# A change to a kernel

A Trainium2 kernel in raw Bass. Each change is traced through the code before it is run; then its result is given, and at the end why.

## The inputs

The reference program's inputs, by name, type and shape:

~~~text
x: float32 [4, 256, 256]
ctx_1024: float32 [4, 256, 128]
g_xattn: float32 [1]
g_ffn: float32 [1]
L0_xattn_in_proj_w: float32 [256, 128]
L0_xattn_conv_w: float32 [256, 4]
L0_xattn_conv_b: float32 [256]
L0_xattn_x_proj_w: float32 [40, 256]
L0_xattn_dt_proj_w: float32 [256, 8]
L0_xattn_dt_proj_b: float32 [256]
L0_xattn_A_log: float32 [256, 16]
L0_xattn_D: float32 [256]
L0_ffn_gate_w: float32 [256, 8]
L0_ffn_gate_b: float32 [8]
L0_ffn_expert_w: float32 [8, 256, 256]
L0_ffn_expert_b: float32 [8, 256]
~~~

## The kernel

This version passes the check below. Parts that the changes do not touch are left out, as marked.

~~~python
from contextlib import ExitStack
import concourse.bass as bass
from concourse import mybir
F32 = mybir.dt.float32
BF16 = mybir.dt.bfloat16
U32 = mybir.dt.uint32
ALU = mybir.AluOpType
ACT = mybir.ActivationFunctionType
P = 128
NB = 4
L = 256
DC = 4
DI = 256
DM = 128
NS = 16
DR = 8
NE = 8
H = DI // P
STRIP = 32
NJ = P // STRIP
GC = P // NS
NK = STRIP // GC
SB = H * NK
STEPS = NB * SB
NT = L // P
XD = DR + 2 * P
BANK = 512
JB = BANK // L
NU = NJ // JB
PARTS = 3
EPS = 1e-5
RESET = 1.0e30
A_LEAST = 1e-27
PAIR = 2
UNITS = NT * NE
WORK = 2
PE_AHEAD = 2
ACT_AHEAD = 2
DA_RING = 4
DU_RING = 3
RING = 7
DIRECT = 2
SUM_LAG = 2
COLS = {}
_at = 0
for _name, _n in (("conv_w", H * DC), ("conv_b", H), ("dt_b", H), ("a_log", H * NK * NJ), ("d", H), ("g", 2),
                  ("gate_b", NE), ("gate_w", 2 * NE), ("iota", NE), ("power", NB * H)):
    COLS[_name] = slice(_at, _at + _n)
    _at += _n
NCOLS = _at
FIRST = (("dt_lo", 0), ("b_rep", 0), ("dt0", 0), ("dt1", 0), ("c_rep", 0), ("dt_lo", 1), ("b_rep", 1))
PREPARE = (("dt_lo", -26), ("b_rep", -25), ("c_rep", -24), ("dt0", -22), ("dt1", -22), ("soft", -20), ("delta", -19),
           ("high", -18), ("rest", -17), ("mid", -12), ("low", -9))
PREPARE_1 = (("c_rep", 0), ("dt0", 0), ("dt1", 0), ("soft", 0), ("delta", 3), ("high", 4), ("rest", 5), ("mid", 7),
             ("low", 8))
Z_AT = (("z_exp", 6), ("z", 13))
FINISH = (("gate", 3), ("yt", 4), ("residual", 4), ("normalize", 6), ("xt", 7), ("logits", 9), ("choose", 9))
UNITS_FROM = 10
UNITS_IN = 13
FINISH_LAG = 4
AHEAD = (("yt", 3), ("residual", 1), ("normalize", 2), ("xt", 0), ("logits", 1), ("choose", 1))
def bank_of(b, unit):
    return NU * SB * (b + 1) + UNITS_FROM + unit * UNITS_IN // UNITS
def summed_late(b, tile):
    return bank_of(b, tile * NE + NE - 1) + FINISH_LAG >= NU * STEPS
def extra(b, unit):
    tile, e = divmod(unit, NE)
    late = summed_late(b, tile)
    return {NE // 2 - 1: [("fold_late" if late else "fold", b, tile)],
            NE - 1: [("combine" if late else "sum", b, tile)]}.get(e, [])
def schedule():
    banks = NU * SB
    last = NB * banks
    at = [[] for _ in range(last + 1)]
    for b in range(NB):
        for name, bank in Z_AT:
            at[banks * b + bank].append((name, b))
    for b in range(1, NB):
        for name, bank in PREPARE_1 if b == 1 else PREPARE:
            at[(0 if b == 1 else banks * b) + bank].append((name, b))
    left = []
    for b in range(NB - 1):
        for name, bank in FINISH:
            at[banks * (b + 1) + bank].append((name, b))
        for unit in range(UNITS):
            here = [("expert", b, unit)] + extra(b, unit)
            bank = bank_of(b, unit)
            if bank < last:
                at[bank] += here
            else:
                left += here
        for tile in range(NT):
            if not summed_late(b, tile):
                at[bank_of(b, tile * NE + NE - 1) + FINISH_LAG].append(("finish", b, tile))
    b = NB - 1
    tail = at[last]
    tail.append(("gate", b))
    for name, ahead in AHEAD:
        tail += left[:ahead] + [(name, b)]
        left = left[ahead:]
    tail += left
    for unit in range(UNITS):
        tail += [("expert", b, unit)] + extra(b, unit)
    return at
SCHEDULE = schedule()
def flamingo_block(nc, ctxt, inpt, xpt, dtwt, vecs, ident_in, pick_in, gather_in, direct_in, x_in, ew_in, eb_in, out):
    es = ExitStack()
    with es:
        def sb(name, shape, dt=F32):
            return es.enter_context(nc.sbuf_tensor(name, shape, dt))
        def pb(name, shape):
            return es.enter_context(nc.psum_tensor(name, shape, F32))
        def sem(name):
            return es.enter_context(nc.semaphore(name))
        turn = nc.dram_tensor("turn", (NB, PARTS, 2, H, P, L), BF16).ap()
        ctx = sb("ctx", [P, NB * L])
        w_in = sb("w_in", [P, DI])
        w_xp = sb("w_xp", [P, H, XD])
        w_dt = sb("w_dt", [DR, DI])
        vec = sb("vec", [P, NCOLS])
        ident = sb("ident", [P, P])
        spread = sb("spread", [PARTS * STRIP, NK, P], BF16)
        gather = sb("gather", [P, NK, STRIP])
        direct = sb("direct", [P, DIRECT, NJ, P])
        xs = sb("xs", [P, NB, H, L])
        ew = sb("ew", [P, 2, NE * DI])
# ... lines 127 to 161 left out
        skip = sb("skip", [P, H, P])
        x1 = sb("x1", [P, NB, NT, DI])
        stats2 = sb("stats2", [P, NB, NT, 6])
        moments2 = sb("moments2", [P, NB, NT, 2])
        var_eps2 = sb("var_eps2", [P, NB, NT])
        rstd2 = sb("rstd2", [P, NB, NT])
        mean_rstd2 = sb("mean_rstd2", [P, NB, NT])
        bias2 = sb("bias2", [P, NB, NT])
        xn = sb("xn", [P, NT, DI])
        xnt = sb("xnt", [P, NB, NT, 2, P])
        logits = sb("logits", [P, NT, NE])
        top = sb("top", [P, NT, 8])
        top_at = sb("top_at", [P, NT, 8], U32)
        top_f = sb("top_f", [P, NT, 2])
        mask0 = sb("mask0", [P, NT, NE])
        mask1 = sb("mask1", [P, NT, NE])
        mask = sb("mask", [P, NB, NT, NE])
        relus = sb("relus", [P, 2, NE * DI])
        delta_ps = pb("delta_ps", [P, 2, BANK])
        du_ps = pb("du_ps", [P, DU_RING, BANK])
        y_ps = pb("y_ps", [P, H, L])
        work = pb("work", [P, WORK, BANK])
        ld_ctx = [sem(f"ld_ctx{q}") for q in range(NB // PAIR)]
        ld_w, ld_xp, ld_vec, ld_sel, ld_x = sem("ld_w"), sem("ld_xp"), sem("ld_vec"), sem("ld_sel"), sem("ld_x")
        ld_direct = sem("ld_direct")
        ld_eb, ld_ew, eb_moved = sem("ld_eb"), sem("ld_ew"), sem("eb_moved")
        turned_out = [sem(f"turned_out{part}") for part in range(PARTS)]
        turned_in = [sem(f"turned_in{n}") for n in range(H + NB - 1)]
        stored = sem("stored")
        ones_made, eb_split, eb_cleared = sem("ones_made"), sem("eb_split"), sem("eb_cleared")
        z_vars, z_rstd, z_bias = sem("z_vars"), sem("z_rstd"), sem("z_bias")
        z_normed, z_exped, z_lned = sem("z_normed"), sem("z_exped"), sem("z_lned")
        z_sigmoid, z_gated = sem("z_sigmoid"), sem("z_gated")
        tanh_done, a_exped, a_made = sem("tanh_done"), sem("a_exped"), sem("a_made")
        in_ready, tap_done, conv_done = sem("in_ready"), sem("tap_done"), sem("conv_done")
        u_done = sem("u_done")
        sp_abs_done, sp_exped, sp_lned = sem("sp_abs_done"), sem("sp_exped"), sem("sp_lned")
        vals_done, high_done, rest_done, mid_done, low_done = (
            sem("vals_done"), sem("high_done"), sem("rest_done"), sem("mid_done"), sem("low_done"))
        work_ready = sem("work_ready")
        work_free = [sem(f"work_free{s}") for s in range(WORK)]
        delta_ready, du_ready, dbu_done, da_ready = (
            sem("delta_ready"), sem("du_ready"), sem("dbu_done"), sem("da_ready"))
        scanned, scaled, summed = sem("scanned"), sem("scaled"), sem("summed")
        yz_done, x1_moments, x1_bias, xn_done = sem("yz_done"), sem("x1_moments"), sem("x1_bias"), sem("xn_done")
        x1_var, x1_rstd, x1_mean = sem("x1_var"), sem("x1_rstd"), sem("x1_mean")
        top_found, top_cast, top_matched = sem("top_found"), sem("top_cast"), sem("top_matched")
        masks_done, res_done = sem("masks_done"), sem("res_done")
        sum_step, experts_summed = sem("sum_step"), sem("experts_summed")
        dve_step, skip_made = sem("dve_step"), sem("skip_made")
        def in_bank(q, h):
            return (delta_ps[:, 0, :], delta_ps[:, 1, :], du_ps[:, 0, :], du_ps[:, 1, :])[q * H + h]
        def v(name, i=None):
            s = vec[:, COLS[name]]
            return s if i is None else s[:, i:i + 1]
        all_tasks = list(FIRST)
        all_tasks += [task for tasks in SCHEDULE for task in tasks]
        order = {}
        def enlist(*item):
            order[item] = len(order)
        for task in all_tasks:
            kind, b = task[0], task[1]
            if kind in ("dt_lo", "b_rep", "c_rep", "dt0", "dt1"):
                enlist(kind, b)
            elif kind == "yt":
                for t in range(NT):
                    enlist("yt", b, t)
            elif kind == "xt":
                for t in range(NT):
                    enlist("xt", b, t)
            elif kind == "logits":
                enlist("logits", b)
            elif kind == "expert":
                enlist(*task)
        def open_slot(pe, *item):
            k = order[item]
            if k >= WORK:
                pe.wait_ge(work_free[k % WORK], k // WORK)
            return work[:, k % WORK, 0:L]
        def await_slot(eng, *item):
            eng.wait_ge(work_ready, order[item] + 1)
            return work[:, order[item] % WORK, 0:L]
        def await_read(eng, *item):
            k = order[item]
            eng.wait_ge(work_free[k % WORK], k // WORK + 1)
        def free_of(*item):
            return work_free[order[item] % WORK]
        def halves_of(b):
            return [slice(h, h + 1) for h in range(H)] if b == 0 else [slice(0, H)]
        def parcels(b, n=None):
            return (0 if b == 0 else H + b - 1) + (len(halves_of(b)) if n is None else n + 1)
        def relu_of(b, t, first, end):
            return relus[:, (b * NT + t) % 2, first * DI:end * DI]
        block = es.enter_context(nc.Block())
        @block.sync
        def _(sp):
# ... lines 258 to 267 left out
            def turn_parts(b):
                if b >= 2:
                    sp.wait_ge(delta_ready, NU * SB * (b - 1))
                    sp.wait_ge(du_ready, NU * SB * (b - 1))
                for n, hs in enumerate(halves_of(b)):
                    for part, done in enumerate((high_done, mid_done, low_done)):
                        sp.wait_ge(done, parcels(b, n))
                        sp.dma_start(turn[b, part, :, hs].rearrange("v h p l -> p v h l"),
                                     parts[:, b % 2, part, :, hs]).then_inc(turned_out[part], 16)
                        if part:
                            gather_part(b, n, hs, part - 1)
                    gather_part(b, n, hs, PARTS - 1)
            def gather_part(b, n, hs, part):
                sp.wait_ge(turned_out[part], 16 * parcels(b, n))
                for which in range(2):
                    source = turn[b, part, which, hs].rearrange("h (j c) l -> c (h j) l", c=STRIP)
                    groups = slice(hs.start * NJ, hs.stop * NJ)
                    sp.dma_start(stack[part * STRIP:(part + 1) * STRIP, b % 2, which, groups],
                                 source).then_inc(turned_in[parcels(b, n) - 1], 16)
            def store(b, t):
                sp.wait_ge(res_done, b * NT + t + 1)
                sp.dma_start(out[b, t * P:(t + 1) * P, :], x1[:, b, t, :]).then_inc(stored, 16)
            turn_parts(0)
            sp.dma_start(ew[:], ew_in).then_inc(ld_ew, 16)
# ... lines 292 to 295 left out
            for tasks in SCHEDULE:
                for task in tasks:
                    if task[0] == "low":
                        turn_parts(task[1])
                    if task[0] in ("combine", "finish"):
                        store(task[1], task[2])
            for arrived in turned_in:
                sp.wait_ge(arrived, 16 * PARTS * 2)
            sp.wait_ge(stored, 16 * NB * NT)
        @block.gpsimd
        def _(pool):
            nc.gpsimd.memset(ones[:], 1.0).then_inc(ones_made, 1)
            pool.wait_ge(ld_eb, 16)
            nc.gpsimd.tensor_copy(ebp[:, 0, :], eb[:]).then_inc(eb_split, 1)
            pool.wait_ge(eb_split, 1)
            nc.gpsimd.tensor_tensor(eb_rest[:], eb[:], ebp[:, 0, :], ALU.subtract).then_inc(eb_split, 1)
            pool.wait_ge(eb_split, 2)
            nc.gpsimd.tensor_copy(ebp[:, 1, :], eb_rest[:]).then_inc(eb_split, 1)
            pool.wait_ge(eb_split, 3)
            nc.gpsimd.tensor_tensor(eb[:], eb_rest[:], ebp[:, 1, :], ALU.subtract).then_inc(eb_split, 1)
            pool.wait_ge(eb_split, 4)
            nc.gpsimd.tensor_copy(ebp[:, 2, :], eb[:]).then_inc(eb_split, 1)
            nc.gpsimd.memset(eb_rows[:], 0.0).then_inc(eb_cleared, 1)
            pool.wait_ge(ld_vec, 16)
            pool.wait_ge(z_vars, 1)
            nc.gpsimd.tensor_tensor(rstd[:], var_eps[:], v("power"), ALU.pow).then_inc(z_rstd, 1)
            pool.wait_ge(z_rstd, 1)
            nc.gpsimd.tensor_tensor(neg_mean_rstd[:], neg_mean[:], rstd[:], ALU.mult).then_inc(z_bias, 1)
            def rest(b, n=0):
                hs = halves_of(b)[n]
                pool.wait_ge(high_done, parcels(b, n))
                if b:
                    pool.wait_ge(mid_done, parcels(b - 1))
                    pool.wait_ge(low_done, parcels(b - 1))
                nc.gpsimd.tensor_tensor(vals_rest[:, :, hs], vals[:, :, hs], parts[:, b % 2, 0, :, hs],
                                        ALU.subtract).then_inc(rest_done, 1)
            def low(b, n=0):
                hs = halves_of(b)[n]
                pool.wait_ge(mid_done, parcels(b, n))
                if b >= 2:
                    pool.wait_ge(turned_out[2], 16 * parcels(b - 2))
                nc.gpsimd.tensor_tensor(parts[:, b % 2, 2, :, hs], vals_rest[:, :, hs], parts[:, b % 2, 1, :, hs],
                                        ALU.subtract).then_inc(low_done, 1)
            def scale_and_bias(b):
                pool.wait_ge(x1_moments, b + 1)
                nc.gpsimd.tensor_scalar(var_eps2[:, b, :], moments2[:, b, :, 1], EPS, 1.0, ALU.add,
                                        ALU.mult).then_inc(x1_var, 1)
                pool.wait_ge(x1_var, b + 1)
                nc.gpsimd.tensor_tensor(rstd2[:, b, :], var_eps2[:, b, :], v("power")[:, 0:NT],
                                        ALU.pow).then_inc(x1_rstd, 1)
                pool.wait_ge(x1_rstd, b + 1)
                nc.gpsimd.tensor_tensor(mean_rstd2[:, b, :], moments2[:, b, :, 0], rstd2[:, b, :],
                                        ALU.mult).then_inc(x1_mean, 1)
                pool.wait_ge(x1_mean, b + 1)
                nc.gpsimd.tensor_scalar(bias2[:, b, :], mean_rstd2[:, b, :], -1.0, 1.0, ALU.mult,
                                        ALU.mult).then_inc(x1_bias, 1)
            def choose_mask(b):
                pool.wait_ge(top_found, b + 1)
                nc.gpsimd.tensor_copy(top_f[:], top_at[:, :, 0:2]).then_inc(top_cast, 1)
                pool.wait_ge(top_cast, b + 1)
                for m, place in ((mask0, 0), (mask1, 1)):
                    for t in range(NT):
                        nc.gpsimd.tensor_scalar(m[:, t, :], v("iota"), top_f[:, t, place:place + 1], None,
                                                ALU.is_equal).then_inc(top_matched, 1)
                pool.wait_ge(top_matched, 2 * NT * (b + 1))
                nc.gpsimd.tensor_tensor(mask[:, b], mask0[:], mask1[:], ALU.add).then_inc(masks_done, 1)
            def fold(b, t):
                for e in (NE // 2 - 2, NE // 2 - 1):
                    await_read(pool, "expert", b, t * NE + e)
                nc.gpsimd.tensor_tensor(relu_of(b, t, 0, 2), relu_of(b, t, 0, 2), relu_of(b, t, 2, 4),
                                        ALU.add).then_inc(sum_step, 1)
            def sum_experts(b, t):
                tile = b * NT + t
                for e in (NE - 4, NE - 3):
                    await_read(pool, "expert", b, t * NE + e)
                pool.wait_ge(sum_step, 3 * tile + 1)
                nc.gpsimd.tensor_tensor(relu_of(b, t, 0, 2), relu_of(b, t, 0, 2), relu_of(b, t, NE - 4, NE - 2),
                                        ALU.add).then_inc(sum_step, 1)
                for e in (NE - 2, NE - 1):
                    await_read(pool, "expert", b, t * NE + e)
                pool.wait_ge(sum_step, 3 * tile + 2)
                nc.gpsimd.tensor_tensor(relu_of(b, t, 0, 2), relu_of(b, t, 0, 2), relu_of(b, t, NE - 2, NE),
                                        ALU.add).then_inc(sum_step, 1)
                pool.wait_ge(sum_step, 3 * tile + 3)
                nc.gpsimd.tensor_tensor(relu_of(b, t, 0, 1), relu_of(b, t, 0, 1), relu_of(b, t, 1, 2),
                                        ALU.add).then_inc(experts_summed, 1)
            run = {"rest": rest, "low": low, "residual": scale_and_bias, "choose": choose_mask, "fold": fold,
                   "sum": sum_experts}
            def scale_states(i):
                b = i // SB
                pool.wait_ge(scanned, NU * (i + 1))
                c_wide = c_rep[:, b % 3, :].rearrange("p (a l) -> p a l", a=1).broadcast_to([P, NJ, L])
                strips = state[:, i % RING, :].rearrange("p (j l) -> p j l", j=NJ)
                nc.gpsimd.tensor_tensor(strips, strips, c_wide,
                                        ALU.mult).then_inc(scaled, 1)
            for n in range(len(halves_of(0))):
                rest(0, n)
# ... lines 393 to 403 left out
        def _(act):
# ... lines 405 to 415 left out
            def exp_delta(m):
                act.wait_ge(delta_ready, m + 1)
                if m >= DA_RING:
                    act.wait_ge(scanned, m - DA_RING + 1)
                for j in range(JB):
                    at = m % (NU * SB) * JB + j
                    cols = slice(j * L, (j + 1) * L)
                    ins = nc.scalar.activation(da[:, m % DA_RING, cols], delta_ps[:, m % 2, cols], ACT.Exp,
                                               scale=a_neg[:, at:at + 1])
                ins.then_inc(da_ready, 1)
            def activate_u(b):
                act.wait_ge(conv_done, H * (b // PAIR + 1))
                nc.scalar.activation(u[:, b], conv[:, :, b * L:(b + 1) * L], ACT.Silu).then_inc(u_done, 1)
# ... lines 429 to 445 left out
            def copy_dt_lo(b):
                ps = await_slot(act, "dt_lo", b)
                nc.scalar.activation(dt_lo[:, b % 2, :], ps[0:DR, :], ACT.Copy).then_inc(free_of("dt_lo", b), 1)
            def copy_rep(name, rep, b):
                if b >= 3:
                    act.wait_ge(dbu_done, NU * SB * (b - 2))
                    act.wait_ge(scaled, SB * (b - 2))
                ps = await_slot(act, name, b)
                nc.scalar.activation(rep[:, b % 3, :], ps, ACT.Copy).then_inc(free_of(name, b), 1)
            def soften(h, b):
                ps = await_slot(act, f"dt{h}", b)
                if b:
                    act.wait_ge(vals_done, parcels(b - 1))
                nc.scalar.activation(sp_abs[:, h, :], ps, ACT.Abs, bias=v("dt_b", h)).then_inc(sp_abs_done, 1)
                nc.scalar.activation(sp_relu[:, h, :], ps, ACT.Relu, bias=v("dt_b", h)).then_inc(
                    free_of(f"dt{h}", b), 1)
            def soft(b):
                for n, hs in enumerate(halves_of(b)):
                    soften_exp(b, n, hs)
            def soften_exp(b, n, hs):
                act.wait_ge(sp_abs_done, H * b + hs.stop)
                nc.scalar.activation(sp_exp[:, hs], sp_abs[:, hs], ACT.Exp, scale=-1.0).then_inc(sp_exped, 1)
                act.wait_ge(sp_exped, parcels(b, n))
                nc.scalar.activation(sp_ln[:, hs], sp_exp[:, hs], ACT.Ln, bias=1.0).then_inc(sp_lned, 1)
            def high(b, n=0):
                hs = halves_of(b)[n]
                act.wait_ge(vals_done, parcels(b, n))
                if b >= 2:
                    act.wait_ge(turned_out[0], 16 * parcels(b - 2))
                nc.scalar.activation(parts[:, b % 2, 0, :, hs], vals[:, :, hs], ACT.Copy).then_inc(high_done, 1)
            def mid(b, n=0):
                hs = halves_of(b)[n]
                act.wait_ge(rest_done, parcels(b, n))
                if b >= 2:
                    act.wait_ge(turned_out[1], 16 * parcels(b - 2))
                nc.scalar.activation(parts[:, b % 2, 1, :, hs], vals_rest[:, :, hs], ACT.Copy).then_inc(mid_done, 1)
            def normalize(b):
                act.wait_ge(x1_bias, b + 1)
                for t in range(NT):
                    if b:
                        await_read(act, "xt", b - 1, t)
                    nc.scalar.activation(xn[:, t, :], x1[:, b, t, :], ACT.Identity, scale=rstd2[:, b, t:t + 1],
                                         bias=bias2[:, b, t:t + 1]).then_inc(xn_done, 1)
            def copy_xnt(b):
                for t in range(NT):
                    ps = await_slot(act, "xt", b, t)
                    nc.scalar.activation(xnt[:, b, t], ps.rearrange("p (k c) -> p k c", k=2), ACT.Copy).then_inc(
                        free_of("xt", b, t), 1)
            def expert(b, unit):
                tile, e = b * NT + unit // NE, unit % NE
                if e == 0:
                    act.wait_ge(masks_done, b + 1)
                    if tile >= 2:
                        act.wait_ge(res_done, tile - 1)
                ps = await_slot(act, "expert", b, unit)
                nc.scalar.activation(relus[:, tile % 2, e * DI:(e + 1) * DI], ps, ACT.Relu,
                                     scale=mask[:, b, unit // NE, e:e + 1]).then_inc(free_of("expert", b, unit), 1)
            run = {"z_exp": exp_z, "dt_lo": copy_dt_lo,
                   "b_rep": lambda b: copy_rep("b_rep", b_rep, b), "c_rep": lambda b: copy_rep("c_rep", c_rep, b),
                   "dt0": lambda b: soften(0, b), "dt1": lambda b: soften(1, b), "soft": soft, "high": high,
                   "mid": mid, "normalize": normalize, "xt": copy_xnt, "expert": expert}
            activate_u(0)
            activate_u(1)
            run["dt_lo"](0)
# ... lines 510 to 543 left out
        def _(dve):
            steps = [0]
            def link(ins):
                steps[0] += 1
                ins.then_inc(dve_step, 1)
                dve.wait_ge(dve_step, steps[0])
            def convolve(q):
                cols = slice(q * PAIR * L, (q + 1) * PAIR * L)
                step_of = [0] * H
                for lag in range(1, DC):
                    for h in range(H):
                        ps = in_bank(q, h).rearrange("p (b l) -> p b l", b=PAIR)
                        acc = conv[:, h, cols].rearrange("p (b l) -> p b l", b=PAIR)
                        if lag == 1:
                            dve.wait_ge(tap_done, H * q + h + 1)
                        else:
                            dve.wait_ge(dve_step, step_of[h])
                        ins = nc.vector.scalar_tensor_tensor(
                            out=acc[:, :, lag:], in0=ps[:, :, :L - lag], scalar=v("conv_w", h * DC + DC - 1 - lag),
                            in1=acc[:, :, lag:], op0=ALU.mult, op1=ALU.add)
                        if lag < DC - 1:
                            steps[0] += 1
                            step_of[h] = steps[0]
                            ins.then_inc(dve_step, 1)
                        else:
                            ins.then_inc(conv_done, 1)
            def gate_of_z(b):
                dve.wait_ge(z_sigmoid, b + 1)
                nc.vector.tensor_tensor(gate_z[:, b % 2], z_norm[:], gate_z[:, b % 2], ALU.mult).then_inc(z_gated, 1)
            def delta(b):
                for n, hs in enumerate(halves_of(b)):
                    dve.wait_ge(sp_exped, parcels(b, n))
                    link(nc.vector.tensor_scalar(sp_rest[:, hs], sp_exp[:, hs], 1.0, -1.0, ALU.add, ALU.add))
                    link(nc.vector.tensor_tensor(sp_fix[:, hs], sp_exp[:, hs], sp_rest[:, hs], ALU.subtract))
                    dve.wait_ge(sp_lned, parcels(b, n))
                    link(nc.vector.tensor_tensor(sp_rest[:, hs], sp_ln[:, hs], sp_fix[:, hs], ALU.add))
                    if b:
                        dve.wait_ge(rest_done, parcels(b - 1))
                    if b == 1:
                        dve.wait_ge(delta_ready, NU * DIRECT)
                    link(nc.vector.tensor_tensor(vals[:, 0, hs], sp_relu[:, hs], sp_rest[:, hs], ALU.add))
                    dve.wait_ge(u_done, b + 1)
                    link(nc.vector.tensor_tensor(vals[:, 1, hs], vals[:, 0, hs], u[:, b, hs], ALU.mult))
                    nc.vector.memset(vals[:, 0, hs, 0:1], RESET).then_inc(vals_done, 1)
            def make_dbu(m):
                b = m // (NU * SB)
                dve.wait_ge(du_ready, m + 1)
                if m % (NU * SB) == 0:
                    await_read(dve, "b_rep", b)
                b_wide = b_rep[:, b % 3, :].rearrange("p (a l) -> p a l", a=1).broadcast_to([P, JB, L])
                bank = du_ps[:, m % DU_RING, :].rearrange("p (j l) -> p j l", j=JB)
                nc.vector.tensor_tensor(bank, bank, b_wide, ALU.mult).then_inc(dbu_done, 1)
            def scan(m):
                dve.wait_ge(dbu_done, m + 1)
                dve.wait_ge(da_ready, m + 1)
                if m % NU == 0 and m >= NU * RING:
                    dve.wait_ge(summed, m // NU - RING + 1)
                cols = slice(m % NU * BANK, (m % NU + 1) * BANK)
                nc.vector.tensor_tensor_scan(state[:, m // NU % RING, cols], da[:, m % DA_RING, :],
                                             du_ps[:, m % DU_RING, :],
                                             0.0, ALU.mult, ALU.add).then_inc(scanned, 1)
            def gate(b):
                dve.wait_ge(summed, (b + 1) * SB)
                dve.wait_ge(z_gated, b + 1)
                nc.vector.tensor_tensor(yz[:], y_ps[:], gate_z[:, b % 2], ALU.mult).then_inc(yz_done, 1)
            def residual(b):
                for t in range(NT):
                    ps = await_slot(dve, "yt", b, t)
                    nc.vector.scalar_tensor_tensor(out=x1[:, b, t, :], in0=ps, scalar=tanh_g[:, 0:1],
                                                   in1=xs[:, b, t, :], op0=ALU.mult,
                                                   op1=ALU.add).then_inc(free_of("yt", b, t), 1)
                for t in range(NT):
                    await_read(dve, "yt", b, t)
                    last = nc.vector.bn_stats(stats2[:, b, t, :], x1[:, b, t, :])
                link(last)
                for t in range(NT):
                    last = nc.vector.bn_aggr(moments2[:, b, t, :], stats2[:, b, t, :])
                last.then_inc(x1_moments, 1)
            def choose(b):
                ps = await_slot(dve, "logits", b)
                gate_b = v("gate_b").rearrange("p (a e) -> p a e", a=1).broadcast_to([P, NT, NE])
                nc.vector.tensor_tensor(logits[:], ps[:, 0:NT * NE].rearrange("p (t e) -> p t e", t=NT), gate_b,
                                        ALU.add).then_inc(free_of("logits", b), 1)
                await_read(dve, "logits", b)
                for t in range(NT):
                    last = nc.vector.max(top[:, t, :], logits[:, t, :])
                link(last)
                for t in range(NT):
                    last = nc.vector.max_index(top_at[:, t, :], top[:, t, :], logits[:, t, :])
                last.then_inc(top_found, 1)
            def fold_late(b, t):
                for e in (NE // 2 - 2, NE // 2 - 1):
                    await_read(dve, "expert", b, t * NE + e)
                link(nc.vector.tensor_tensor(relu_of(b, t, 0, 2), relu_of(b, t, 0, 2), relu_of(b, t, 2, 4), ALU.add))
            def finish(b, t):
                dve.wait_ge(experts_summed, b * NT + t + 1)
                nc.vector.scalar_tensor_tensor(out=x1[:, b, t, :], in0=relu_of(b, t, 0, 1),
                                               scalar=half_tanh[:, 0:1], in1=x1[:, b, t, :], op0=ALU.mult,
                                               op1=ALU.add).then_inc(res_done, 1)
            def combine(b, t):
                def relu(first, end):
                    return relu_of(b, t, first, end)
                def onto_x1(e):
                    return nc.vector.scalar_tensor_tensor(out=x1[:, b, t, :], in0=relu(e, e + 1),
                                                          scalar=half_tanh[:, 0:1], in1=x1[:, b, t, :],
                                                          op0=ALU.mult, op1=ALU.add)
                for e in (NE - 4, NE - 3):
                    await_read(dve, "expert", b, t * NE + e)
                link(nc.vector.tensor_tensor(relu(0, 2), relu(0, 2), relu(NE - 4, NE - 2), ALU.add))
                link(nc.vector.tensor_tensor(relu(0, 1), relu(0, 1), relu(1, 2), ALU.add))
                await_read(dve, "expert", b, t * NE + NE - 2)
                link(nc.vector.tensor_tensor(relu(0, 1), relu(0, 1), relu(NE - 2, NE - 1), ALU.add))
                link(onto_x1(0))
                await_read(dve, "expert", b, t * NE + NE - 1)
                onto_x1(NE - 1).then_inc(res_done, 1)
            run = {"z": gate_of_z, "delta": delta, "gate": gate, "residual": residual,
                   "choose": choose, "fold_late": fold_late, "finish": finish, "combine": combine}
            convolve(0)
            convolve(1)
            dve.wait_ge(ld_x, 16)
            for t in range(NB * H):
                last = nc.vector.bn_stats(stats[:, t, :], xs[:, t // H, t % H, :])
            link(last)
            for t in range(NB * H):
                last = nc.vector.bn_aggr(moments[:, t, :], stats[:, t, :])
            link(last)
            nc.vector.tensor_scalar(neg_mean[:], moments[:, :, 0], -1.0, None, ALU.mult)
            nc.vector.tensor_scalar(var_eps[:], moments[:, :, 1], EPS, None, ALU.add).then_inc(z_vars, 1)
            dve.wait_ge(a_exped, 1)
            nc.vector.tensor_scalar(a_neg[:], a_exp[:], A_LEAST, -1.0, ALU.max, ALU.mult).then_inc(a_made, 1)
            dve.wait_ge(tanh_done, 1)
            link(nc.vector.tensor_scalar(half_tanh[:], tanh_g[:, 1:2], 0.5, None, ALU.mult))
            delta(0)
            make_dbu(0)
            for i in range(STEPS):
                for n in range(NU):
                    if NU * i + n + 1 < NU * STEPS:
                        make_dbu(NU * i + n + 1)
                    scan(NU * i + n)
                    for task in SCHEDULE[NU * i + n]:
                        if task[0] in run:
                            run[task[0]](*task[1:])
            c_last = c_rep[:, (NB - 1) % 3, :].rearrange("p (a l) -> p a l", a=1).broadcast_to([P, NJ, L])
            await_read(dve, "c_rep", NB - 1)
            dve.wait_ge(scanned, NU * STEPS)
            dve.wait_ge(scaled, STEPS - 1)
            strips = state[:, (STEPS - 1) % RING, :].rearrange("p (j l) -> p j l", j=NJ)
            nc.vector.tensor_tensor(strips, strips, c_last,
                                    ALU.mult).then_inc(scaled, 1)
            for task in SCHEDULE[NU * STEPS]:
                if task[0] in run:
                    run[task[0]](*task[1:])
        @block.tensor
        def _(pe):
# ... lines 698 to 704 left out
            def project_u(name, cols, b):
                pe.wait_ge(u_done, b + 1)
                ps = open_slot(pe, name, b)
                for h in range(H):
                    ins = nc.tensor.matmul(ps[0:cols.stop - cols.start, :], w_xp[:, h, cols], u[:, b, h, :],
                                           start=(h == 0), stop=(h == H - 1))
                ins.then_inc(work_ready, 1)
            def project_dt(h, b):
                await_read(pe, "dt_lo", b)
                ps = open_slot(pe, f"dt{h}", b)
                nc.tensor.matmul(ps, w_dt[:, h * P:(h + 1) * P], dt_lo[:, b % 2, :], start=True,
                                 stop=True).then_inc(work_ready, 1)
            def spread_into(m, bank, which):
                b, s = divmod(m // NU, SB)
                h, k = divmod(s, NK)
                j = m % NU * JB
                if m >= NU * DIRECT:
                    strips = slice(h * NJ + j, h * NJ + j + JB)
                    return nc.tensor.matmul(bank, spread[:, k, :], stack[:, b % 2, which, strips, :], start=True,
                                            stop=True)
                for n in range(JB):
                    ins = nc.tensor.matmul(bank[:, n * L:(n + 1) * L], direct[:, k, j + n, :], vals[:, which, h, :],
                                           start=True, stop=True)
                return ins
            def spread_unit(m):
                b = m // (NU * SB)
                if m == 0:
                    pe.wait_ge(ld_direct, 16)
# ... lines 733 to 736 left out
                if m == NU * DIRECT:
                    pe.wait_ge(turned_in[0], 16 * PARTS * 2)
                if m == NU * NK or b and m == NU * SB * b:
                    pe.wait_ge(turned_in[parcels(b) - 1], 16 * PARTS * 2)
                if m >= DU_RING:
# ... lines 742 to 746 left out
            def sum_states(i):
                b, s = divmod(i, SB)
                h, k = divmod(s, NK)
                pe.wait_ge(scaled, i + 1)
# ... lines 751 to 760 left out
            def turn_y(b):
                pe.wait_ge(yz_done, b + 1)
                for t in range(NT):
                    ps = open_slot(pe, "yt", b, t)
                    for h in range(H):
                        ins = nc.tensor.transpose(ps[:, h * P:(h + 1) * P], yz[:, h, t * P:(t + 1) * P], ident[:])
                    ins.then_inc(work_ready, 1)
            def turn_xn(b):
                for t in range(NT):
                    pe.wait_ge(xn_done, b * NT + t + 1)
                    ps = open_slot(pe, "xt", b, t)
                    for k in range(2):
                        ins = nc.tensor.transpose(ps[:, k * P:(k + 1) * P], xn[:, t, k * P:(k + 1) * P], ident[:])
                    ins.then_inc(work_ready, 1)
            def choose(b):
                for t in range(NT):
                    await_read(pe, "xt", b, t)
                ps = open_slot(pe, "logits", b)
                gate_w = v("gate_w").rearrange("p (k e) -> p k e", k=2)
                for t in range(NT):
                    for k in range(2):
                        ins = nc.tensor.matmul(ps[:, t * NE:(t + 1) * NE], xnt[:, b, t, k, :], gate_w[:, k, :],
                                               start=(k == 0), stop=(k == 1))
                ins.then_inc(work_ready, 1)
            def expert(b, unit):
                t, e = divmod(unit, NE)
                cols = slice(e * DI, (e + 1) * DI)
                if b == 0 and unit == 0:
                    pe.wait_ge(ld_ew, 16)
                    pe.wait_ge(eb_moved, 16 * PARTS)
                    pe.wait_ge(ones_made, 1)
                ps = open_slot(pe, "expert", b, unit)
                nc.tensor.matmul(ps, ones[:], eb_rows[:, cols], start=True, stop=False)
                for k in range(2):
                    ins = nc.tensor.matmul(ps, xnt[:, b, t, k, :], ew[:, k, cols], start=False, stop=(k == 1))
                ins.then_inc(work_ready, 1)
            run = {"dt_lo": lambda b: project_u("dt_lo", slice(0, DR), b),
                   "b_rep": lambda b: project_u("b_rep", slice(DR, DR + P), b),
                   "c_rep": lambda b: project_u("c_rep", slice(DR + P, DR + 2 * P), b),
                   "dt0": lambda b: project_dt(0, b), "dt1": lambda b: project_dt(1, b),
                   "yt": turn_y, "xt": turn_xn, "logits": choose, "expert": expert}
            pe.wait_ge(ld_xp, 32)
            for name, b in FIRST:
# ... lines 804 to 820 left out
def kernel(x, ctx_1024, g_xattn, g_ffn, L0_xattn_in_proj_w, L0_xattn_conv_w, L0_xattn_conv_b, L0_xattn_x_proj_w,
# ... lines 822 to 827 left out
    def halves(a):
        a = np.asarray(a).reshape(H, P, -1)
        return a.transpose(1, 0, 2).reshape(P, -1)
    def rows(a):
        return np.broadcast_to(np.asarray(a).reshape(1, -1), (P, np.asarray(a).size))
    a_log = np.asarray(L0_xattn_A_log).reshape(H, NJ, NK, GC, NS).transpose(3, 4, 0, 2, 1).reshape(P, H * NK * NJ)
    vecs = np.concatenate([
        halves(L0_xattn_conv_w), halves(L0_xattn_conv_b), halves(L0_xattn_dt_proj_b), a_log, halves(L0_xattn_D),
        rows(g_xattn), rows(g_ffn), rows(L0_ffn_gate_b), halves(L0_ffn_gate_w),
        rows(np.arange(NE, dtype=np.float32)), rows(np.full(NB * H, -0.5, np.float32))], axis=1)
# ... lines 838 to 843 left out
    xp = np.concatenate([xp[:DR], np.tile(xp[DR:DR + NS], (GC, 1)), np.tile(xp[DR + NS:], (GC, 1))], axis=0)
    arrays = {
# ... lines 846 to 851 left out
        "pick_in": np.tile(choice, (PARTS, 1, 1)).astype(ml_dtypes.bfloat16),
# ... lines 853 to 861 left out
    aps = {k: nc.dram_tensor(k, a.shape, mybir.dt.from_np(a.dtype), kind="ExternalInput").ap()
           for k, a in arrays.items()}
    out = nc.dram_tensor("out", (NB, L, DI), F32, kind="ExternalOutput").ap()
    flamingo_block(nc, **aps, out=out)
    return run_bass_kernel_spmd(nc, [arrays], core_ids=[0]).results[0]["out"]
~~~

## The check

Each version is built for the chip and then run in the instruction-level simulator with its race detector on. The run must end, and the outputs must be finite and agree with the reference within bounds. A version can fail by a data race, a semaphore race, a deadlock, NaN or inf, wrong values, a read of memory that it has not written, or a refusal by the build. The simulator fills memory that was never written with NaN and refuses most reads of bytes that still belong to an earlier tile.

## Change 1, to the kernel above

~~~diff
--- before.py
+++ after.py
@@ -54,12 +54,17 @@
 PREPARE_1 = (("c_rep", 0), ("dt0", 0), ("dt1", 0), ("soft", 0), ("delta", 3), ("high", 4), ("rest", 5), ("mid", 7),
              ("low", 8))
 Z_AT = (("z_exp", 6), ("z", 13))
-FINISH = (("gate", 3), ("yt", 4), ("residual", 4), ("normalize", 6), ("xt", 7), ("logits", 9), ("choose", 9))
-UNITS_FROM = 10
-UNITS_IN = 13
+FINISH = (("gate", 3), ("yt", 4), ("residual", 5), ("normalize", 7), ("xt", 8), ("logits", 10), ("choose", 11))
+FINISH_2 = (("gate", 3), ("yt", 4), ("residual", 5), ("normalize", 6), ("xt", 7), ("logits", 9), ("choose", 10))
+UNITS_FROM = 12
+UNITS_IN = 14
+UNITS_FROM_2 = 11
+UNITS_IN_2 = 13
 FINISH_LAG = 4
-AHEAD = (("yt", 3), ("residual", 1), ("normalize", 2), ("xt", 0), ("logits", 1), ("choose", 1))
+AHEAD = (("yt", 1), ("residual", 0), ("xt", 3), ("logits", 0), ("choose", 0))
 def bank_of(b, unit):
+    if b == NB - 2:
+        return NU * SB * (b + 1) + UNITS_FROM_2 + unit * UNITS_IN_2 // UNITS
     return NU * SB * (b + 1) + UNITS_FROM + unit * UNITS_IN // UNITS
 def summed_late(b, tile):
     return bank_of(b, tile * NE + NE - 1) + FINISH_LAG >= NU * STEPS
@@ -78,17 +83,20 @@
     for b in range(1, NB):
         for name, bank in PREPARE_1 if b == 1 else PREPARE:
             at[(0 if b == 1 else banks * b) + bank].append((name, b))
-    left = []
+    left, sums = [], []
     for b in range(NB - 1):
-        for name, bank in FINISH:
+        for name, bank in FINISH_2 if b == NB - 2 else FINISH:
             at[banks * (b + 1) + bank].append((name, b))
         for unit in range(UNITS):
-            here = [("expert", b, unit)] + extra(b, unit)
             bank = bank_of(b, unit)
             if bank < last:
-                at[bank] += here
+                at[bank].append(("expert", b, unit))
+                if summed_late(b, unit // NE):
+                    sums += extra(b, unit)
+                else:
+                    at[bank] += extra(b, unit)
             else:
-                left += here
+                left += [("expert", b, unit)] + extra(b, unit)
         for tile in range(NT):
             if not summed_late(b, tile):
                 at[bank_of(b, tile * NE + NE - 1) + FINISH_LAG].append(("finish", b, tile))
@@ -96,8 +104,15 @@
     tail = at[last]
     tail.append(("gate", b))
     for name, ahead in AHEAD:
-        tail += left[:ahead] + [(name, b)]
-        left = left[ahead:]
+        count = 0
+        while count < ahead:
+            count += left[0][0] == "expert"
+            tail.append(left.pop(0))
+        tail.append((name, b))
+        if name == "residual":
+            tail += [sums.pop(0), ("normalize", b)] if sums else [("normalize", b)]
+        if name == "xt":
+            tail += sums
     tail += left
     for unit in range(UNITS):
         tail += [("expert", b, unit)] + extra(b, unit)
@@ -204,7 +219,7 @@
             sem("delta_ready"), sem("du_ready"), sem("dbu_done"), sem("da_ready"))
         scanned, scaled, summed = sem("scanned"), sem("scaled"), sem("summed")
         yz_done, x1_moments, x1_bias, xn_done = sem("yz_done"), sem("x1_moments"), sem("x1_bias"), sem("xn_done")
-        x1_var, x1_rstd, x1_mean = sem("x1_var"), sem("x1_rstd"), sem("x1_mean")
+        x1_last, x1_var, x1_rstd, x1_mean = sem("x1_last"), sem("x1_var"), sem("x1_rstd"), sem("x1_mean")
         top_found, top_cast, top_matched = sem("top_found"), sem("top_cast"), sem("top_matched")
         masks_done, res_done = sem("masks_done"), sem("res_done")
         sum_step, experts_summed = sem("sum_step"), sem("experts_summed")
@@ -337,6 +352,11 @@
                 nc.gpsimd.tensor_tensor(parts[:, b % 2, 2, :, hs], vals_rest[:, :, hs], parts[:, b % 2, 1, :, hs],
                                         ALU.subtract).then_inc(low_done, 1)
             def scale_and_bias(b):
+                if b == NB - 1:
+                    pool.wait_ge(x1_last, 1)
+                    nc.gpsimd.tensor_tensor(rstd2[:, b, :], var_eps2[:, b, :], v("power")[:, 0:NT],
+                                            ALU.pow).then_inc(x1_rstd, 1)
+                    return
                 pool.wait_ge(x1_moments, b + 1)
                 nc.gpsimd.tensor_scalar(var_eps2[:, b, :], moments2[:, b, :, 1], EPS, 1.0, ALU.add,
                                         ALU.mult).then_inc(x1_var, 1)
@@ -350,6 +370,8 @@
                 nc.gpsimd.tensor_scalar(bias2[:, b, :], mean_rstd2[:, b, :], -1.0, 1.0, ALU.mult,
                                         ALU.mult).then_inc(x1_bias, 1)
             def choose_mask(b):
+                if b == NB - 1:
+                    return
                 pool.wait_ge(top_found, b + 1)
                 nc.gpsimd.tensor_copy(top_f[:], top_at[:, :, 0:2]).then_inc(top_cast, 1)
                 pool.wait_ge(top_cast, b + 1)
@@ -480,6 +502,8 @@
                     act.wait_ge(turned_out[1], 16 * parcels(b - 2))
                 nc.scalar.activation(parts[:, b % 2, 1, :, hs], vals_rest[:, :, hs], ACT.Copy).then_inc(mid_done, 1)
             def normalize(b):
+                if b == NB - 1:
+                    return
                 act.wait_ge(x1_bias, b + 1)
                 for t in range(NT):
                     if b:
@@ -618,7 +642,19 @@
                 link(last)
                 for t in range(NT):
                     last = nc.vector.bn_aggr(moments2[:, b, t, :], stats2[:, b, t, :])
-                last.then_inc(x1_moments, 1)
+                if b < NB - 1:
+                    last.then_inc(x1_moments, 1)
+                    return
+                link(last)
+                nc.vector.tensor_scalar(var_eps2[:, b, :], moments2[:, b, :, 1], EPS, None, ALU.add).then_inc(x1_last, 1)
+            def normalize_last(b):
+                if b < NB - 1:
+                    return
+                dve.wait_ge(x1_rstd, b + 1)
+                for t in range(NT):
+                    await_read(dve, "xt", b - 1, t)
+                    nc.vector.tensor_scalar(xn[:, t, :], x1[:, b, t, :], moments2[:, b, t, 0:1], rstd2[:, b, t:t + 1],
+                                            ALU.subtract, ALU.mult).then_inc(xn_done, 1)
             def choose(b):
                 ps = await_slot(dve, "logits", b)
                 gate_b = v("gate_b").rearrange("p (a e) -> p a e", a=1).broadcast_to([P, NT, NE])
@@ -630,7 +666,17 @@
                 link(last)
                 for t in range(NT):
                     last = nc.vector.max_index(top_at[:, t, :], top[:, t, :], logits[:, t, :])
-                last.then_inc(top_found, 1)
+                if b < NB - 1:
+                    last.then_inc(top_found, 1)
+                    return
+                link(last)
+                link(nc.vector.tensor_copy(top_f[:], top_at[:, :, 0:2]))
+                iota = v("iota").rearrange("p (a e) -> p a e", a=1).broadcast_to([P, NT, NE])
+                for m, place in ((mask0, 0), (mask1, 1)):
+                    last = nc.vector.tensor_tensor(m[:], iota, top_f[:, :, place:place + 1].broadcast_to([P, NT, NE]),
+                                                   ALU.is_equal)
+                link(last)
+                nc.vector.tensor_tensor(mask[:, b], mask0[:], mask1[:], ALU.add).then_inc(masks_done, 1)
             def fold_late(b, t):
                 for e in (NE // 2 - 2, NE // 2 - 1):
                     await_read(dve, "expert", b, t * NE + e)
@@ -657,7 +703,7 @@
                 await_read(dve, "expert", b, t * NE + NE - 1)
                 onto_x1(NE - 1).then_inc(res_done, 1)
             run = {"z": gate_of_z, "delta": delta, "gate": gate, "residual": residual,
-                   "choose": choose, "fold_late": fold_late, "finish": finish, "combine": combine}
+                   "normalize": normalize_last, "choose": choose, "fold_late": fold_late, "finish": finish, "combine": combine}
             convolve(0)
             convolve(1)
             dve.wait_ge(ld_x, 16)
~~~

### Trace

**1. The diff in order.**
- FINISH moves residual, normalize, xt, logits and choose later. FINISH_2 serves b=2. UNITS_FROM/UNITS_IN become 12/14, or 11/13 for b=2. AHEAD shrinks.
- `schedule()` splits `left` from `sums`. The tail pops from `left` by expert count and gains `("normalize", 3)`.
- New semaphore `x1_last`.
- Pool: `scale_and_bias(3)` does only the pow; `choose_mask(3)` returns.
- ACT: `normalize(3)` returns.
- DVE: `residual(3)` writes `var_eps2`, new `normalize_last` writes `xn`, and `choose(3)` writes `top_f`, `mask0`, `mask1`, `mask`.

**2. Constants and unit banks.** NU=2, SB=8, 16 banks per b, last=64, UNITS=16.
- b=0: units at 28 to 41. Unit 7 is at 34, so finish is at 38; unit 15 is at 41, so finish is at 45.
- b=1: 44 to 57, finishes at 54 and 61. 61 < 64, so neither is late.
- b=2: unit 0 at 59, unit 6 at 48+11+4=63, unit 7 at 64. Units 0..6 stay in banks and 7..15 go to `left`. Both tiles are late.

Pool therefore still sums exactly tiles 0..3, and `sum_step` thresholds 3*tile+1 stay in order.

**3. The tail list.** `sums` holds only fold_late(2,0), from unit 3. By hand: gate 3; expert 7; yt 3; residual 3; fold_late(2,0); normalize 3; combine(2,0) with experts 8, 9, 10; xt 3; logits 3; choose 3; expert 11; fold_late(2,1); experts 12..15; combine(2,1); then b=3. Is anything lost or doubled? The pop takes combine(2,0) without counting it, then three experts, and `sums` is empty at xt. Each item occurs once, and fold precedes combine.

**4. Slots when residual trails yt by a bank.** yt takes both `work` slots. For b=1, yt is at 36 after expert(0,10), and expert(0,11) is at 37. PE must wait there for DVE's residual at 37. DVE needs `make_dbu(38)` and `scan(37)` first. Experts of b=0 are appended before residual 1, and Pool's fold(0,1) may block on expert 11, but DVE residual waits for no Pool task. The PE loop around the spreads is left out; the constants PE_AHEAD=2 and ACT_AHEAD=2 indicate enough lead, and the same shape at b=2 (yt 52, expert 11 and residual 53) needs only spread 54. For b=0, yt is at 20, residual at 21, and the next slot user, dt_lo(3), is at 22. No cycle is visible.

**5. Logits to choose to expert.** b=0: logits 26 follows dt0(3), dt1(3), freed by ACT; choose is at 27, unit 0 at 28. b=1: 42, 43, 44. b=2: 57, after expert(1,15); 58; 59. At 59 ACT waits `masks_done` 3. Pool's choose(2) needs DVE's choice at 58; even if Pool first scales step 29, that needs `scanned` 60, so da for bank 59. `exp_delta` leads by ACT_AHEAD, which covers it as far as the printed lines show.

**6. Relus ring.** Tile 2 starts at 44 and wants `res_done` 1 (bank 38). Tile 3, at 51, wants 2 (45). Tile 4, at 59, wants 3 (54). Tile 5, unit 8 in the tail, wants 4 (61). Tile 6 wants 5, from combine(2,0), which is ahead of it. Tile 7 wants 6, from combine(2,1). All are earlier in DVE's order.

**7. Tail by engine.** PE: expert 7 opens its slot with no new dependence; yt waits `yz_done` 4 from gate; expert 8 needs slots freed by residual. DVE: fold_late waits experts 2 and 3, already banked. normalize waits `x1_rstd` 4, which Pool gives after `x1_last` 1. combine(2,0) waits expert 7, issued before yt. Then PE xt waits `xn_done` 7 and 8, which DVE gave before combine. choose waits logits, which wait ACT's xt copies behind experts 8..10; expert 8 has its masks and `res_done` 4. No wait points forward. The final `sum_states` placement is left out (sum_states partly left out too) and unchanged.

**8. Two engines on one semaphore.** `xn_done`: ACT gives 1..6, DVE 7 and 8. Can DVE's overtake ACT's 6? PE waited 6 before xt(2,1), then made logits 2 and experts 0 to 7 of b=2; DVE's yt(3) slot comes after these on PE. Ordered. `masks_done`: Pool gives 1..3, DVE the fourth. ACT waited for 3 before freeing expert(2,0); PE needed that slot before later work; DVE waits `work_ready` for logits 3. Ordered, so the wait for 3 cannot be met by DVE's increment. `x1_rstd` is Pool's alone, value 4 at b=3.

**9. WAR on shared buffers.** `xn[:, t]`: `await_read(dve, "xt", b - 1, t)` shows ACT copied the transpose, so PE had finished reading. `top_f`, `mask0`, `mask1`: Pool's b=2 reads end before `masks_done` 3, covered by the chain of step 8. `var_eps2[:, 3]` and `rstd2[:, 3]` are separate slices.

**10. DVE read after write.** The Trainium skill's page on the Vector engine says its DRAIN is no fence for a following read; a semaphore wait makes it safe. bn_aggr is followed by `link(last)` before `var_eps2` and before `moments2` serves as scalar. The Pool round trip orders `rstd2`. In choose, max_index, the cast and both compares are each followed by a link before their reader. The compare link carries only the second compare's increment; is mask0 complete? It is: the link waits for the completion of the mask1 compare, which comes behind the mask0 compare in DVE's strict FIFO queue, and the link on the t=1 aggregate covers the t=0 one in the same way. `x1` was awaited through the yt frees.

**11. Values and operands.** (x1 - mean)*rstd equals the former scale and bias form. Both pointer scalars are fp32, which the shared-dtype rule allows. `top_f[:, :, place:place+1]` broadcasts [P,2,1] to [P,2,8]; iota broadcasts on the middle dim as gate_b does. The copy converts U32 to F32 by value. All operands are SBUF from partition 0. `x1_bias` stops at 3 and nobody waits for 4.

**12. Weighing.** No fault was found. The riskiest new access is DVE's write of `xn`, closed by `await_read(dve, "xt", b - 1, t)`, with the mixed increments of `masks_done` next. What remains uncertain is the left-out loop placement around the shifted banks. The forecast is a pass.

Verdict before the run: it passes the check (chance of passing: 82 in 100).

### Result

The version passed the check. It also gave the right result on a Trainium2 chip.

## Why change 1 passed

A near version failed with a data race:

~~~text
RaceCondition: Single-core race (core 0)
WRITE(relus) without proper synchronization with prior op WRITE(relus) which is DVE instruction #251, but this WRITE is only synchronized with DVE instructions through #250.
Prior Instruction I-1564 : DVE TensorTensor wait:S[work_free1]>=32 out=[dt.float32@relus_set+2048:[[4096, 128], [1, 512]]] in=[dt.float32@relus_set+2048:[[4096, 128], [1, 512]], dt.float32@relus_set+3072:[[4096, 128], [1, 512]]] op=AluOpType.add  update:S[dve_step]++1
[cut]
~~~

From that version to this one:

~~~diff
--- before.py
+++ after.py
@@ -58,8 +58,8 @@
 FINISH_2 = (("gate", 3), ("yt", 4), ("residual", 5), ("normalize", 6), ("xt", 7), ("logits", 9), ("choose", 10))
 UNITS_FROM = 12
-UNITS_IN = 16
+UNITS_IN = 14
 UNITS_FROM_2 = 11
 UNITS_IN_2 = 13
-FINISH_LAG = 5
+FINISH_LAG = 4
 AHEAD = (("yt", 1), ("residual", 0), ("xt", 3), ("logits", 0), ("choose", 0))
 def bank_of(b, unit):
~~~

The easiest place to break is the count `res_done`. ACT guards the reuse of a `relus` half with `act.wait_ge(res_done, tile - 1)`, which names a number of finished tiles, not which ones. DVE must therefore finish tiles in order.

With `UNITS_IN = 14` and `FINISH_LAG = 4`, unit 15 of b=1 is at 44+13=57. Its finish is at 61, below 64, so `summed_late` is false and `finish` precedes `combine(2,0)`.

In the near version the unit is at 59, and 59+5=64 makes the tile late. `sums` becomes fold_late(1,1), combine(1,1), fold_late(2,0). The first is popped at residual. `combine(2,0)` comes from `left` before xt, and the other two follow xt. The fourth `res_done` then comes from `combine(2,0)`, and ACT may overwrite tile 3's half.

The message fits. The prior add reads `relus_set+3072`, 1024 elements past 2048, which is `relu(4, 6)` in the odd half. `work_free1>=32` is order 63, expert(1,13). So #251 is the first add of `combine(1,1)`, directly after `combine(2,0)`. The later write is likely ACT's expert(2,8). The rule comes from the code and the message. Either constant alone gives 62 or 63, still not late (not run).

The trace in hindsight. The forecast was right. Steps 2 and 6 decided it: b=1 finishes at 54 and 61, and tile 5 "wants 4 (61)", ahead of `combine(2,0)` in DVE's order. Step 3's tail order recounts correctly. Step 1 errs, without effect: the tail does not gain `("normalize", 3)`, since the old `AHEAD` already put it there; what is new is that the `residual` branch places it and that DVE runs it. Step 12 ranked the `xn` write as riskiest, while the near version broke at the `relus` reuse that step 6 had closed. Steps 4, 5 and 7 leaned on left-out loop placement (PE and ACT lead, final `sum_states`). The runs settle the deadlock doubt there.

To carry over. When a schedule constant moves a tile across a late/not-late threshold, recompute the threshold for every batch and check that work finishes in the order a counting semaphore such as `res_done` assumes.
